# A change to a kernel

A Trainium2 kernel in Tile for eight cores. Each change is traced through the code before it is run; then its result is given, and at the end why.

## The inputs

From the reference program:

~~~python
kernel_name = 'mk_prb_d1_jaxref_r4_b1caac'
_drawn_inputs = setup_float32
def setup_float32(seed: int=0):
    np.random.seed(seed)
    _w = jnp.asarray
    def _L0_attn_setup():
        import jax, jax.numpy as jnp
        import numpy as np
        H = 16
        G = 16
        R = 4
        WIN = 64
        NEG = -1000000000.0
        key = jax.random.key(0)
        ks = jax.random.split(key, 9)
        dm, D = (256, 256 // H)
        s = 0.02
        return {'x': jax.random.normal(ks[0], (1, 512, dm), dtype=jnp.float32), 'Wq': jax.random.normal(ks[1], (dm, dm), dtype=jnp.float32) * s, 'Wk': jax.random.normal(ks[2], (dm, dm), dtype=jnp.float32) * s, 'Wv': jax.random.normal(ks[3], (dm, dm), dtype=jnp.float32) * s, 'Wo': jax.random.normal(ks[4], (dm, dm), dtype=jnp.float32) * s, 'Wck': jax.random.normal(ks[5], (G * D, D), dtype=jnp.float32) * s, 'Wcv': jax.random.normal(ks[6], (G * D, D), dtype=jnp.float32) * s, 'Wg': jax.random.normal(ks[7], (D, 3), dtype=jnp.float32) * s, 'bg': jnp.zeros((3,), dtype=jnp.float32)}
    _L0_attn_in = _L0_attn_setup()
    def _L0_ffn_setup():
        import jax, jax.numpy as jnp
        import numpy as np
        E = 8
        K = 2
        CAP_FACTOR = 1.0
        key = jax.random.key(0)
        k0, k1, k2, k3 = jax.random.split(key, 4)
        B, S, M, H = (4, 512, 256, 1024)
        x = jax.random.normal(k0, (B, S, M), jnp.float32)
        wg = jax.random.normal(k1, (M, E), jnp.float32) * 0.02
        w1 = jax.random.normal(k2, (E, M, H), jnp.float32) * 0.02
        b1 = jnp.zeros((E, H), jnp.float32)
        w2 = jax.random.normal(k3, (E, H, M), jnp.float32) * 0.02
        b2 = jnp.zeros((E, M), jnp.float32)
        return {'x': x, 'wg': wg, 'w1': w1, 'b1': b1, 'w2': w2, 'b2': b2}
    _L0_ffn_in = _L0_ffn_setup()
    _d = {'L0_attn_x': _L0_attn_in['x'], 'L0_attn_Wq': _L0_attn_in['Wq'], 'L0_attn_Wk': _L0_attn_in['Wk'], 'L0_attn_Wv': _L0_attn_in['Wv'], 'L0_attn_Wo': _L0_attn_in['Wo'], 'L0_attn_Wck': _L0_attn_in['Wck'], 'L0_attn_Wcv': _L0_attn_in['Wcv'], 'L0_attn_Wg': _L0_attn_in['Wg'], 'L0_attn_bg': _L0_attn_in['bg'], 'L0_ffn_wg': _L0_ffn_in['wg'], 'L0_ffn_w1': _L0_ffn_in['w1'], 'L0_ffn_b1': _L0_ffn_in['b1'], 'L0_ffn_w2': _L0_ffn_in['w2'], 'L0_ffn_b2': _L0_ffn_in['b2']}
    _x0 = _d['L0_attn_x']
    _d['L0_attn_x'] = jax.random.normal(jax.random.fold_in(jax.random.key(0), 1), (4, 2048, 256), dtype=_x0.dtype)
    del _x0
    return _d
def setup_float32(seed=0):
    import zlib
    import numpy as np
    out = dict(_drawn_inputs(seed))
    spreads = {'L0_attn_bg': (0.0, 0.8), 'L0_ffn_b1': (0.0, 0.8), 'L0_ffn_b2': (0.0, 0.53)}
    factors = {'L0_attn_Wq': 8.0,
     'L0_attn_Wk': 8.0,
     'L0_attn_Wv': 6.656,
     'L0_attn_Wo': 6.631,
     'L0_attn_Wck': 8.0,
     'L0_attn_Wcv': 8.0,
     'L0_attn_Wg': 8.0,
     'L0_ffn_w1': 3.087}
    for name, (base, spread) in spreads.items():
        noise = np.random.default_rng([zlib.crc32(name.encode()), seed]).standard_normal(out[name].shape)
        drawn = base * np.exp(spread * noise) if base else spread * noise
        out[name] = jnp.asarray(drawn.astype(out[name].dtype))
    for name, factor in factors.items():
        out[name] = (out[name] * factor).astype(out[name].dtype)
    return out
def setup_inputs():
    return {k: jnp.asarray(v).astype(jnp.bfloat16) for k, v in setup_float32(0).items()}
~~~

## The kernel

This version passes the check below. Parts that the changes do not touch are left out, as marked.

~~~python
import contextlib
import numpy as np
import ml_dtypes
import concourse.bass as bass
from concourse import mybir
from concourse.kernels.custom_comms import mesh as cc_mesh
F32 = mybir.dt.float32
BF = mybir.dt.bfloat16
U32 = mybir.dt.uint32
I32 = mybir.dt.int32
AF = mybir.ActivationFunctionType
OP = mybir.AluOpType
AX = mybir.AxisListType
T, DM, NH, G, NB = 2048, 256, 16, 16, 128
NT, NJ = 16, 4
NEG = -1.0e9
BIG = 1.0e9
NTOK, NTT = 1024, 8
NE, HID, NS = 8, 1024, 23
CAP = 2048.0
OVER = 300
RMAX = 1.0e28
WB = 2
VW = 288
CQ, CWG, CW3, CK, CV, NW = 0, 256, 264, 272, 528, 784
def input_shard_spec():
    return {"L0_attn_x": (("core_a", "core_b"), None, None)}
def _consts():
# ... lines 29 to 31 left out
    bf["mean"] = np.full((128, 128), 1.0 / 256.0)
    bf["mbd"] = p[:, None] // 16 == np.arange(8)[None, :]
    z = np.zeros((2, 128, 224))
    for r in range(4):
# ... lines 36 to 40 left out
    bf["epat"] = np.where((p[:, None] % 32 >= 16) & (s[None, :] // 16 == p[:, None] % 32 - 16), -BIG, 0.0)
    sl = np.arange(8)
    bf["mbk"] = p[:, None] // 16 % 4 == (sl // 2)[None, :]
    bf["m4"] = p[:, None] // 32 == np.arange(4)[None, :]
    bf["zlo"] = np.stack([p % 32 < 16, p % 32 >= 16], 1)
# ... lines 46 to 53 left out
    bf["iota"] = np.tile(np.arange(128)[None, :], (128, 1))
    bf["pidx"] = np.tile(p[:, None], (1, NS))
    bf["tidx"] = np.tile(np.repeat(np.arange(8), 2)[None, :], (128, 1))
    bf["m128"] = np.tile(128.0 * np.arange(24)[None, :], (128, 1))
    bf["lt8"] = np.tile((np.arange(8)[:, None] > np.arange(8)[None, :]).reshape(1, 64), (128, 1))
    bf["eye8"] = np.tile(np.eye(8).reshape(1, 64), (128, 1))
    rep = np.zeros((128, 128))
    for i in range(16):
        rep[i, p % 16 == i] = 1.0
    bf["rep"] = rep
    return bf
def _consts_h(hh):
# ... lines 66 to 88 left out
def _pack(bf):
    offs, cols = {}, 0
    for k, a in bf.items():
        offs[k] = (cols, a.shape[1])
        cols += a.shape[1]
    blob = np.zeros((128, cols), dtype=ml_dtypes.bfloat16)
    for k, a in bf.items():
        blob[:, offs[k][0] : offs[k][0] + offs[k][1]] = np.asarray(a, dtype=np.float32).astype(ml_dtypes.bfloat16)
    return blob, offs, cols
def _order_weights():
    w = np.zeros((64, 8 * 8), dtype=ml_dtypes.bfloat16)
    for c in range(8):
        for m in range(8):
            key = (c // 2, 2 * m + c % 2)
            for r in range(8):
                for m2 in range(8):
                    w[r * 8 + m2, c * 8 + m] = (r // 2, 2 * m2 + r % 2) < key
    return w
def kernel(tc, ins, outs):
    nc = tc.nc
    V, S, PE, PO, SY = nc.vector, nc.scalar, nc.tensor, nc.gpsimd, nc.sync
# ... lines 110 to 117 left out
    with contextlib.ExitStack() as es:
        cp = es.enter_context(tc.sbuf_pool(name="const", bufs=1))
# ... lines 120 to 123 left out
        ps_m = es.enter_context(tc.psum_pool(name="ps_m", bufs=3))
        dr = es.enter_context(tc.tile_pool(name="dram", bufs=1, space=bass.MemoryType.DRAM))
        sp = es.enter_context(tc.sbuf_pool(name="setup", bufs=1))
# ... lines 127 to 129 left out
        xo = cp.tile([128, NTT, DM], BF, name="xo")
        xv = x_d[0].rearrange("(m u p) d -> u p m d", u=2, p=128)
        xs = {}
        def load_x(j, eng):
            xs[j] = sp.tile([128, 4, DM], BF, name="xs", tag="xs", bufs=2)
            eng.dma_start(out=xs[j][:], in_=x_d[0, 512 * j : 512 * (j + 1), :].rearrange("(n p) d -> p n d", p=128))
        load_x(0, S)
        SY.dma_start(out=xo[:], in_=xv[bass.ds(hh, 1)].rearrange("u p m d -> p (u m) d"))
        wall = sp.tile([128, 2, NW], BF, name="wall", tag="a4", bufs=1)
        S.dma_start(out=wall[:, :, CK : CK + 256], in_=ins["L0_attn_Wk"][:, :].rearrange("(k p) c -> p k c", p=128))
        cb = cp.tile([128, ncol], BF, name="cb")
        PO.dma_start(out=cb[:], in_=blob_d[:, :])
        def C(k):
            o, n = offs[k]
            return cb[:, o : o + n]
        load_x(1, SY)
        S.dma_start(out=wall[:, :, CQ : CQ + 256], in_=ins["L0_attn_Wq"][:, :].rearrange("(k p) c -> p k c", p=128))
        SY.dma_start(out=wall[:, :, CV : CV + 256], in_=ins["L0_attn_Wv"][:, :].rearrange("(k p) c -> p k c", p=128))
        S.dma_start(out=wall[:, :, CWG : CWG + 8], in_=ins["L0_ffn_wg"][:, :].rearrange("(k p) c -> p k c", p=128))
        chb = cp.tile([128, nch], BF, name="chb")
        SY.dma_start(out=chb[:], in_=blobh_d[:, bass.ds(hh * nch, nch)])
        def CH(k):
            o, n = offh[k]
            return chb[:, o : o + n]
        wct = sp.tile([16, 2, 16, 16], BF, name="wct")
        for i, nm in enumerate(("L0_attn_Wck", "L0_attn_Wcv")):
            PO.dma_start(out=wct[:, i], in_=ins[nm][:, :].rearrange("(g d) c -> d g c", d=16))
        wgt = cp.tile([16, 3], BF, name="wgt")
        PO.dma_start(out=wgt[:], in_=ins["L0_attn_Wg"][:, :])
        bg = cp.tile([1, 3], BF, name="bg")
        PO.dma_start(out=bg[:], in_=ins["L0_attn_bg"][:].unsqueeze(0))
        wo = cp.tile([128, 2, 256], BF, name="wo")
        S.dma_start(out=wo[:], in_=ins["L0_attn_Wo"][:, :].rearrange("(k p) c -> p k c", p=128))
        b1s = cp.tile([8, HID], BF, name="b1s")
        b2s = cp.tile([8, DM], BF, name="b2s")
        PO.dma_start(out=b1s[:], in_=ins["L0_ffn_b1"][:, :])
        PO.dma_start(out=b2s[:], in_=ins["L0_ffn_b2"][:, :])
        oww = cp.tile([64, 8], BF, name="oww")
        SY.dma_start(out=oww[:], in_=ow_d[:, bass.ds(pid * 8, 8)])
        ident = C("ident")
        mbd = C("mbd")
        ka = cp.tile([128, 4, 128 + T], BF, name="ka")
        vA = cp.tile([128, NT + 1, VW], BF, name="vA")
        vcA = cp.tile([128, VW], BF, name="vcA")
        kcbd = cp.tile([128, 4, 4, NB], BF, name="kcbd")
        qtm = cp.tile([128, NTT, NH, 16], BF, name="qtm")
        lgt = cp.tile([128, NTT, 11], F32, name="lgt")
        gtb = cp.tile([128, 3, NTT], F32, name="gtb")
        cmb = [cp.tile([128, 4, 128], BF, name=f"cmb{u}") for u in range(2)]
        rmx = cp.tile([128, 8], F32, name="rmx")
        om = [cp.tile([128, 4, 256], BF, name=f"om{u}") for u in range(2)]
        z0f = cp.tile([128, 2], F32, name="z0f")
        epsc = cp.tile([128, 1], F32, name="epsc")
        V.memset(epsc[:], 1e-5)
        PO.memset(vA[:, 0, :], 0.0)
        PO.memset(vA[:, 1:, 272:VW], 0.0)
# ... lines 186 to 189 left out
        mv = sp.tile([128, NT, 2], F32, name="mv")
        rs = sp.tile([128, NT], F32, name="rs")
        rsb = sp.tile([128, 2, NT], BF, name="rsb")
        mvo = cp.tile([128, NTT, 2], F32, name="mvo")
        rso = cp.tile([128, NTT], F32, name="rso")
        xT = {}
        def stats(src, dst, i):
            st = wp.tile([128, 6], F32, name="st", tag="st", bufs=4)
            V.bn_stats(st[:], src)
            V.bn_aggr(dst[:, i, :], st[:])
        def transpose4(src, key, ev=None):
            dst = xT[key] = sp.tile([128, 2, 512], BF, name="xT", tag="xT", bufs=3)
            tp = ps_m.tile([128, 2, 512], BF, name="tp", tag="m")
            for i in range(4):
                for k in range(2):
                    PE.transpose(tp[:, k, 128 * i : 128 * i + 128], src[:, i, 128 * k : 128 * k + 128], ident)
            if ev is None:
                S.activation(dst[:], tp[:], AF.Copy)
            else:
                V.tensor_copy(dst[:], tp[:])
        def rstd(dst, src, sl):
            S.activation(dst[:, sl], src[:, sl, 1], AF.Sqrt, bias=epsc[:])
            V.reciprocal(dst[:, sl], dst[:, sl])
        def xstat(j):
            if j >= 2:
                load_x(j, SY)
            for i in range(4):
                stats(xs[j][:, i, :], mv, 4 * j + i)
            sl = slice(4 * j, 4 * j + 4)
            rstd(rs, mv, sl)
            V.tensor_copy(rsb[:, 0, sl], rs[:, sl])
            V.tensor_tensor(rsb[:, 1, sl], rs[:, sl], rsb[:, 0, sl], OP.subtract)
            dm = wp.tile([128, 2, 2], F32, name="dm", tag="dm", bufs=2)
            dr_ = wp.tile([128, 2], F32, name="dr_", tag="dr_", bufs=2)
            mvv = mv[:, sl, :].rearrange("p (m u) c -> p u m c", u=2)
            rsv = rs[:, sl].rearrange("p (m u) -> p u m", u=2)
            osl = slice(2 * j, 2 * j + 2)
            V.tensor_tensor(dr_[:], rsv[:, 1], rsv[:, 0], OP.subtract)
            V.scalar_tensor_tensor(rso[:, osl], dr_[:], z0f[:, 1:2], rsv[:, 0], OP.mult, OP.add)
            V.tensor_tensor(dm[:], mvv[:, 1], mvv[:, 0], OP.subtract)
            V.scalar_tensor_tensor(mvo[:, osl, :], dm[:], z0f[:, 1:2], mvv[:, 0], OP.mult, OP.add)
        V.tensor_copy(z0f[:, 0:1], CH("z0"))
        V.tensor_copy(z0f[:, 1:2], CH("hv"))
        whl = [sp.tile([128, 2, n], BF, name=f"whl{u}") for u, n in enumerate((NW, CV))]
        def centre(c0, n):
            pwm = ps_m.tile([128, 512], F32, name="pwm", tag="m")
            for k in range(2):
                PE.matmul(pwm[:, 0:n], C("mean"), wall[:, k, c0 : c0 + n], start=(k == 0), stop=(k == 1))
            wcen = sp.tile([128, 2, 512], F32, name="wcen", tag="kkB", bufs=1)
            V.tensor_tensor(wcen[:, :, 0:n], wall[:, :, c0 : c0 + n],
                            pwm[:, 0:n].unsqueeze(1).to_broadcast([128, 2, n]), OP.subtract)
            V.tensor_copy(whl[0][:, :, c0 : c0 + n], wcen[:, :, 0:n])
            nl = 256 if c0 == CK else n
            PO.tensor_tensor(whl[1][:, :, c0 : c0 + nl], wcen[:, :, 0:nl], whl[0][:, :, c0 : c0 + nl], OP.subtract)
# ... lines 244 to 248 left out
        wav = sp.tile([128, 2, 16], F32, name="wav")
        wavb = sp.tile([128, 2, 16], BF, name="wavb")
        wavT = sp.tile([16, 256], BF, name="wavT")
        V.tensor_reduce(wav[:], wall[:, :, CQ : CQ + 256].rearrange("p k (h d) -> p k d h", d=16), AX.X, OP.add)
        V.tensor_scalar(wavb[:], wav[:], 1.0 / 16.0, None, OP.mult)
        tpw = ps_m.tile([128, 1024], BF, name="tpw", tag="m")
# ... lines 255 to 257 left out
        pw3 = ps_m.tile([128, 512], F32, name="pw3", tag="m")
# ... lines 259 to 264 left out
        bdk = sp.tile([128, 16, 8, 16], BF, name="bdk", tag="bdk", bufs=1)
        bdv = sp.tile([128, 16, 8, 16], BF, name="bdv", tag="a4", bufs=1)
        pwc = ps_m.tile([128, 2, 256], F32, name="pwc", tag="m")
        for i in range(2):
            PE.matmul(pwc[:, i, :], C("rep")[0:16, :], wct[:, i].rearrange("p g c -> p (g c)"), start=True, stop=True)
        wc8 = sp.tile([128, 2, 16, 16], BF, name="wc8")
        S.activation(wc8[:].rearrange("p i g c -> p i (g c)"), pwc[:], AF.Copy)
        mbf = sp.tile([128, 2, 8], F32, name="mbf")
        V.tensor_copy(mbf[:, 0], C("mbk"))
        V.tensor_copy(mbf[:, 1], mbd)
        for i, dst in enumerate((bdk, bdv)):
            for h in range(8):
                S.activation(dst[:, :, h, :], wc8[:, i], AF.Copy, scale=mbf[:, i, h : h + 1])
        for u in range(2):
            V.tensor_copy(cmb[u][:].rearrange("p a b -> p (a b)"), CH("cm1t"))
        zlf = cp.tile([128, 2], F32, name="zlf")
        V.tensor_copy(zlf[:], C("zlo"))
        parf = cp.tile([128, 2], F32, name="parf")
        V.tensor_copy(parf[:], C("par"))
        kmx = cp.tile([8, NJ], F32, name="kmx")
        qmx = cp.tile([128, 2], F32, name="qmx")
        kq = cp.tile([128, 2, 2], BF, name="kq")
        V.memset(kq[:], 0.0)
        shift = cp.tile([128, 2], F32, name="shift")
        def qproj(m):
            pq = ps_m.tile([128, 512], F32, name="pq", tag="m")
            ops = [(u, k) for u in range(2) for k in range(2)]
            for ix, (u, k) in enumerate(ops):
                PE.matmul(pq[:, 0:267], xT[f"o{m // 4}"][:, k, 128 * (m % 4) : 128 * (m % 4) + 128], whl[u][:, k, 0:267],
                          start=(ix == 0), stop=(ix == 3))
            S.activation(qtm[:, m].rearrange("p h d -> p (h d)"), pq[:, 0:256], AF.Copy, scale=rso[:, m : m + 1])
            V.tensor_scalar(lgt[:, m, :], pq[:, 256:267], rso[:, m : m + 1], None, OP.mult)
        def qbound(g, late_=False):
            sq = sp.tile([128, 4, NH, 16], BF, name="sqq", tag="s2", bufs=2)
            src = qtm[:, 4 * g : 4 * g + 4]
            if late_:
                PO.tensor_tensor(sq[:], src, src, OP.mult)
            else:
                S.activation(sq[:], src, AF.Square)
            q2 = sp.tile([128, 64], F32, name="q2n", tag="q2n", bufs=1)
            V.tensor_reduce(q2[:], sq[:].rearrange("p i h d -> p (i h) d"), AX.X, OP.add)
            V.tensor_reduce(qmx[:, g : g + 1], q2[:], AX.X, OP.max)
        def kshift(g):
            V.tensor_copy(kq[:, g, 0:1], qmx[:, g : g + 1])
            kmm = cp.tile([8, 1], F32, name=f"kmm{g}")
            V.tensor_reduce(kmm[:], kmx[:, 0 : 2 * g + 2], AX.X, OP.max)
            V.tensor_copy(kq[0:8, g, 1:2], kmm[:])
            tk = ps_m.tile([128, 1024], BF, name="tk", tag="m")
            for u in range(2):
                PE.transpose(tk[0:1, 128 * u : 128 * u + 128], kq[:, g, u : u + 1], ident)
            mm2 = cp.tile([1, 2], F32, name=f"mm2{g}")
            V.tensor_reduce(mm2[:], tk[0:1, 0:256].rearrange("p (a b) -> p a b", a=2), AX.X, OP.max)
            ms = cp.tile([1, 1], F32, name=f"ms{g}")
            V.tensor_tensor(ms[:], mm2[:, 0:1], mm2[:, 1:2], OP.add)
            V.tensor_scalar(ms[:], ms[:], 0.125 * 1.03, -70.0, OP.mult, OP.add)
            msb = cp.tile([1, 1], BF, name=f"msb{g}")
            V.tensor_scalar(msb[:], ms[:], 1.01, 0.0, OP.mult, OP.max)
            psh = ps_m.tile([128, 512], F32, name="psh", tag="m")
# ... lines 323 to 325 left out
        def kprep(j, late_):
            pr_ = ps_m.tile([128, 512], F32, name="prr", tag="m")
            for i in range(4):
                for u in range(2):
                    PE.matmul(pr_[:, 128 * i : 128 * i + 128],
                              rsb[:, u, 4 * j + i : 4 * j + i + 1].to_broadcast([128, 128]), ident,
                              start=(u == 0), stop=(u == 1))
            rb = sp.tile([128, 512], F32, name="rb", tag="rb", bufs=2)
            if late_:
                V.tensor_copy(rb[:], pr_[:])
            else:
                S.activation(rb[:], pr_[:], AF.Copy)
            yield 600, 0
            H = j // 2
            if j % 2 == 0:
                if H == 0:
                    kTt[H] = wp.tile([128, 2, 2, 1024], BF, name="kkA", tag="cq", bufs=1)
                else:
                    kTt[H] = sp.tile([128, 2, 2, 1024], BF, name="kkB", tag="kkB", bufs=1)
                vTt[H] = sp.tile([128, 2, 1024], BF, name=f"vT{H}", tag=f"vT{H}", bufs=1)
            js = slice(512 * (j % 2), 512 * (j % 2) + 512)
            kT, klo = kTt[H][:, 0, :, js], kTt[H][:, 1, :, js]
            for o in range(2):
                pm = ps_m.tile([128, 512], F32, name="pm", tag="m")
                for ix in range(4):
                    u, k = ix // 2, ix % 2
                    PE.matmul(pm[:], whl[u][:, k, CK + 128 * o : CK + 128 * o + 128], xT[j][:, k, :],
                              start=(ix == 0), stop=(ix == 3))
                kt32 = sp.tile([128, 512], F32, name="kt32", tag="kt", bufs=2)
                V.tensor_tensor(kt32[:], pm[:], rb[:], OP.mult)
                V.tensor_copy(kT[:, o, :], kt32[:])
                PO.tensor_tensor(klo[:, o, :], kt32[:], kT[:, o, :], OP.subtract)
                for h in range(8):
                    hd = 8 * o + h
                    SY.dma_start(
                        out=ka[32 * (hd % 4) : 32 * (hd % 4) + 16, hd // 4, 128 + 512 * j : 640 + 512 * j],
                        in_=kT[16 * h : 16 * h + 16, o, :])
                yield 1100, 1000
            sq = sp.tile([128, 2, 512], BF, name="sqk", tag="s2", bufs=2)
            S.activation(sq[:], kT, AF.Square)
            yield 0, 2000
            km2 = cp.tile([8, 2], F32, name=f"km2{j}")
            for o in range(2):
                nrm = ps_m.tile([128, 512], F32, name="nrm", tag="m")
                PE.matmul(nrm[0:8, :], mbd, sq[:, o], start=True, stop=True)
                V.tensor_reduce(km2[:, o : o + 1], nrm[0:8, :], AX.X, OP.max)
            V.tensor_reduce(kmx[:, j : j + 1], km2[:], AX.X, OP.max)
            yield 500, 1000
        def onehot(H):
            dst = ka[:, :, 128 + 1024 * H : 1152 + 1024 * H].rearrange("p q (a b) -> p q a b", b=256)
            src = C("epat").unsqueeze(1).unsqueeze(1).to_broadcast([128, 4, 4, 256])
            if H == 0:
                S.activation(dst, src, AF.Copy)
            else:
                V.tensor_copy(dst, src)
        def vprep(j, late_):
            vT = vTt[j // 2][:, :, 512 * (j % 2) : 512 * (j % 2) + 512]
            vtm = sp.tile([128, 4, 256], BF, name="vtm", tag="s2", bufs=2)
            for i2 in range(2):
                pm = ps_m.tile([128, 2, 256], F32, name="pmv", tag="m")
                for i in range(2):
                    tt = 4 * j + 2 * i2 + i
                    for k in range(2):
                        PE.matmul(pm[:, i, :], xT[j][:, k, 128 * (tt % 4) : 128 * (tt % 4) + 128],
                                  whl[0][:, k, CV : CV + 256], start=(k == 0), stop=(k == 1))
                t0 = 4 * j + 2 * i2
                if late_:
                    V.tensor_tensor(vtm[:, 2 * i2 : 2 * i2 + 2], pm[:],
                                    rs[:, t0 : t0 + 2].unsqueeze(2).to_broadcast([128, 2, 256]), OP.mult)
                else:
                    for i in range(2):
                        S.activation(vtm[:, 2 * i2 + i], pm[:, i], AF.Copy, scale=rs[:, t0 + i : t0 + i + 1])
                PO.tensor_copy(vA[:, 1 + t0 : 3 + t0, 0:272].rearrange("p a (h e) -> p a h e", e=17)[:, :, :, 0:16],
                               vtm[:, 2 * i2 : 2 * i2 + 2].rearrange("p i (h d) -> p i h d", d=16))
                yield 550, 1500
            tp = ps_m.tile([128, 2, 512], BF, name="vtp", tag="m")
            for i in range(4):
                for o in range(2):
                    PE.transpose(tp[:, o, 128 * i : 128 * i + 128], vtm[:, i, 128 * o : 128 * o + 128], ident)
            if late_:
                V.tensor_copy(vT, tp[:])
            else:
                S.activation(vT, tp[:], AF.Copy)
            yield 550, 1500
        def compress(b0_, n, kT, klo, vT):
            bs = slice(b0_, b0_ + n)
            hi = sp.tile([128, 2, 2, n], BF, name="kchi", tag="kchi", bufs=1)
            lo = sp.tile([128, 2, 2, n], BF, name="kclo", tag="kclo", bufs=1)
            for q2_ in range(2):
                pk = [ps_m.tile([128, 512], F32, name="pk", tag="m") for _ in range(2)]
                for g in range(16):
                    for u, src in enumerate((kT, klo)):
                        for hf in range(2):
                            hs = slice(64 * hf, 64 * hf + 64)
                            PE.matmul(pk[hf][:, 0:n], bdk[hs, g].rearrange("p a b -> p (a b)"),
                                      src[hs, q2_, :].rearrange("p (n g) -> p g n", g=16)[:, g, :],
                                      start=(g + u == 0), stop=(g + u == 16), skip_group_check=True)
                for hf in range(2):
# ... lines 424 to 433 left out
            pm = ps_m.tile([128, 512], F32, name="pmc", tag="m")
            for o in range(2):
                for g in range(16):
                    PE.matmul(pm[bs, 128 * o : 128 * o + 128],
                              vT[:, o, :].rearrange("p (n g) -> p g n", g=16)[:, g, :],
                              bdv[:, g].rearrange("p a b -> p (a b)"), start=(g == 0), stop=(g == 15))
                yield 1100, 300
            V.tensor_copy(vcA[bs, 0:272].rearrange("p (h e) -> p h e", e=17)[:, :, 0:16],
                          pm[bs, 0:256].rearrange("p (h d) -> p h d", d=16))
        def drain(gen):
            for _ in gen:
                pass
        def masks(g, quad, res, kept=None):
            def new(pool, shape, dt, name, **kw):
                if kept is None:
                    return pool.tile(shape, dt, name=name, **kw)
                if pool is ps_m:
                    return kept["tp"] if dt == BF else kept["s"]
                if name not in kept:
                    pool, tag, bufs = {"q2": (sp, "s2", 2), "cmt": (sp, "s2", 2), "qa": (sp, "kkB", 1)}.get(name, (pool, None, 0))
                    if tag:
                        kw = {"tag": tag, "bufs": bufs}
                    kept[name] = pool.tile(shape, dt, name=name, **kw)
                return kept[name]
# ... lines 458 to 464 left out
            for i in range(4):
                PE.transpose(tp[:, 128 * i : 128 * i + 128], qq[:, i].rearrange("p a b -> p (a b)"), ident)
            ev = (lambda o_, i_: S.activation(o_, i_, AF.Copy)) if (g, quad) == (0, 0) else V.tensor_copy
            ev(q2[:], tp[:, 0:512])
            yield 300, 1300
# ... lines 470 to 474 left out
            for i in range(4):
# ... lines 476 to 483 left out
                for r in range(4):
                    V.max(mx[:, r, :], sc[:, r, 0:n])
                dst = cq[:, i, 0 : m + 1, :, 16:32]
                V.tensor_tensor(dst, sc[:, :, 0:n].rearrange("p r (a b) -> p a r b", b=16),
                                mx[:, :, 3:4].unsqueeze(1).to_broadcast([128, m + 1, 4, 16]), OP.is_lt)
                nd = cm[:, i].rearrange("p (r z) -> p r z", z=32)[:, :, 31]
# ... lines 490 to 513 left out
            for a in range(0, len(todo), 8):
                ch = todo[a : a + 8]
                tp = new(ps_m, [128, 1024], BF, "qap", tag="m")
                for ix, (c, i, P) in enumerate(ch):
                    PE.transpose(tp[:, 128 * ix : 128 * ix + 128], cq[:, i, P].rearrange("p a b -> p (a b)"), ident)
                ev(qa[:, ch[0][0] : ch[0][0] + 128 * len(ch)], tp[:, 0 : 128 * len(ch)])
# ... lines 520 to 523 left out
        def split_keys(g, quad):
            kzt[(g, quad)] = []
            for a in range(2):
                t = sp.tile([128, T], BF, name="kz", tag=(("a4", "bdk"), ("vT0", "vT1"))[quad % 2][a], bufs=1)
                V.tensor_scalar(t[:], ka[:, quad, 128:], parf[:, a : a + 1], None, OP.mult)
                kzt[(g, quad)].append(t)
        def local_keys(g, quad):
            t = wp.tile([128, 1024], BF, name="kl", tag="kl", bufs=2)
            PO.dma_start(out=t[:], in_=ka[:, quad, bass.ds(hp_ * 128 + 1024 * g, 1024)])
            klt2[(g, quad)] = t
            if g:
                split_keys(g, quad)
        vlt = {}
        def local_vals(g):
            t = wp.tile([128, 8, VW], BF, name="vl", tag="vl", bufs=1)
            PO.dma_start(out=t[:], in_=vA[:, bass.ds(hp_ + 8 * g, 8), :])
            vlt[g] = t
        def jobs(g, quad, ops):
# ... lines 542 to 547 left out
            J = []
            def get(key, pool, name, tag):
                if key not in st:
                    st[key] = pool.tile([128, 512], F32, name=name, tag=tag)
                return st[key]
            def comp(a):
                def sc():
                    t = st["c", a] = ps_s.tile([128, 2, 512], F32, name="sct", tag="s")
# ... lines 556 to 568 left out
                def ex():
                    p = st["pc", a] = pp.tile([128, 2, 512], BF, name="pc", tag="pt", bufs=4)
                    S.activation(p[0 : nb - 1], st["c", a][0 : nb - 1], AF.Exp, scale=0.25)
                def post():
                    if a == 0:
                        return
                    oc = ps_m.tile([128, 512], F32, name="oc", tag="m")
                    for r in range(4):
                        h = 4 * quad + r
                        PE.matmul(oc[32 * r : 32 * r + 32, :], vcA[0 : nb - 1, 17 * h : 17 * h + 32],
                                  st["pc", r // 2][0 : nb - 1, r % 2, :], start=True, stop=True, skip_group_check=True)
                    st["ob", 0] = wp.tile([128, 512], BF, name="osb", tag="osb", bufs=4)
                    V.tensor_copy(st["ob", 0][:], oc[:])
                return sc, ex, post, 2, 1000
            def halo(a):
                def sc():
                    t = st["h", a] = ps_s.tile([128, 2, 512], F32, name="slh", tag="s")
                    for i in range(4):
                        for a_ in range(2):
                            r = 2 * a + a_
                            PE.matmul(t[:, a_, 32 * i : 32 * i + 32], kl[32 * r : 32 * r + 16, 256 * i : 256 * i + 128],
                                      q2[32 * r : 32 * r + 16, 128 * i : 128 * i + 32], start=True, stop=True,
                                      skip_group_check=True)
                def ex():
                    if a == 0:
                        st["plh"] = pp.tile([128, 4, 128], BF, name="plh", tag="plh", bufs=1)
                    plh = st["plh"]
                    S.activation(plh[:, 2 * a : 2 * a + 2], st["h", a][:, :, 0:128], AF.Exp, scale=0.25, bias=sh)
                    if a == 1:
                        PO.tensor_tensor(plh[:].rearrange("p a (i c) -> p (a i) c", c=32),
                                         plh[:].rearrange("p a (i c) -> p (a i) c", c=32),
                                         lmask[:, 128:160].unsqueeze(1).to_broadcast([128, 16, 32]), OP.mult)
                return sc, ex, (lambda: None), 1, 250
            def own(a):
                def sc():
                    t = st["o", a] = ps_s.tile([128, 2, 512], F32, name="slo", tag="s")
                    for i in range(4):
                        for a_ in range(2):
                            r = 2 * a + a_
                            PE.matmul(t[:, a_, 128 * i : 128 * i + 128],
                                      kl[32 * r : 32 * r + 16, 256 * i + 128 : 256 * i + 256],
                                      q2[32 * r : 32 * r + 16, 128 * i : 128 * i + 128], start=True, stop=True,
                                      skip_group_check=True)
                def ex():
                    pl = st["pl", a] = pp.tile([128, 2, 512], BF, name="pl", tag="pl", bufs=2)
                    S.activation(pl[:], st["o", a][:], AF.Exp, scale=0.25, bias=sh)
                    (V if a else PO).tensor_tensor(pl[:].rearrange("p a (i c) -> p (a i) c", c=128),
                                     pl[:].rearrange("p a (i c) -> p (a i) c", c=128),
                                     lmask[:, 0:128].unsqueeze(1).to_broadcast([128, 8, 128]), OP.mult)
                def post():
                    if a == 0:
                        return
                    ol = ps_m.tile([128, 512], F32, name="ol", tag="m")
# ... lines 622 to 632 left out
                    st["ob", 2] = wp.tile([128, 512], BF, name="osb", tag="osb", bufs=4)
# ... lines 634 to 638 left out
            def sel(ui, a):
                u = units[ui]
                def sc():
                    ss = st["s", a] = ps_s.tile([128, 2, 512], F32, name="ss", tag="s")
                    for kt, c0 in u:
                        P = kt // 2
# ... lines 645 to 660 left out
                def ex():
                    pt = st["pt", ui, a] = pp.tile([128, 2, 512], BF, name="pt", tag="pt", bufs=4)
                    S.activation(pt[:], st["s", a][:], AF.Exp, scale=0.25, bias=sh)
                def post():
                    if a == 0:
                        return
                    if ui == 0:
                        st["os"] = ps_o.tile([128, 512], F32, name="os", tag="o")
                    os_ = st["os"]
                    for kt, c0 in u:
                        P = kt // 2
# ... lines 672 to 678 left out
                    if ui == len(units) - 1:
                        st["ob", 1] = wp.tile([128, 512], BF, name="osb", tag="osb", bufs=4)
# ... lines 681 to 687 left out
        def norm(g, quad, osb):
            yield 0, 1300
            tpa = ps_m.tile([128, 2, 4, 4, 32], BF, name="tpa", tag="m")
# ... lines 691 to 693 left out
            lz = wp.tile([128, 3, 4, 4], F32, name="lz", tag="lz", bufs=2)
            rc = wp.tile([128, 3, 4, 4], F32, name="rc", tag="rc", bufs=2)
            cf = wp.tile([128, 3, 4, 4], F32, name="cf", tag="cf", bufs=2)
            pr = wp.tile([128, 3, 16, 16], F32, name="pr", tag="pr", bufs=1)
            def half(tp, b0_, n):
                bsl = slice(b0_, b0_ + n)
                V.tensor_scalar(lz[:, bsl], tp[:, :, :, :, 16], 1e-35, None, OP.max)
                V.reciprocal(rc[:, bsl], lz[:, bsl])
                V.tensor_tensor(cf[:, bsl], rc[:, bsl],
                                gtb[:, bsl, 4 * g : 4 * g + 4].unsqueeze(3).to_broadcast([128, n, 4, 4]), OP.mult)
                V.tensor_tensor(pr[:, bsl].rearrange("p b i d -> p (b i) d"),
                                tp[:].rearrange("p b i r c -> p (b i r) c")[:, :, 0:16],
                                cf[:, bsl].rearrange("p b i r -> p (b i r)").unsqueeze(2).to_broadcast([128, 16 * n, 16]),
                                OP.mult)
            half(tpa, 0, 2)
            yield 600, 500
            tpb = ps_m.tile([128, 1, 4, 4, 32], BF, name="tpb", tag="m")
# ... lines 711 to 726 left out
        def flag(g):
            fm = cp.tile([128, 1], F32, name=f"fm{g}")
            fb_ = cp.tile([128, 1], BF, name=f"fb{g}")
            fi = cp.tile([1, 1], I32, name=f"fi{g}")
            V.tensor_reduce(fm[:], rmx[:, 4 * g : 4 * g + 4], AX.X, OP.max)
            V.tensor_scalar(fb_[:], fm[:], RMAX, None, OP.is_gt)
            pf = ps_m.tile([128, 512], F32, name="pf", tag="m")
            PE.matmul(pf[0:1, 0:1], fb_[:], C("ones")[:, 0:1], start=True, stop=True)
            V.tensor_copy(fi[:], pf[0:1, 0:1])
            lflag[g] = fi
        def exact(g):
            hb = sp.tile([128, 4, 128], BF, name="hb", tag="oa", bufs=1)
            zn = cp.tile([128, 1], F32, name=f"zn{g}")
# ... lines 740 to 744 left out
            vl = sp.tile([128, 2, VW], BF, name="vlx", tag="xT", bufs=3)
            kl = sp.tile([128, 1024], BF, name="klx", tag="rb", bufs=2)
            p = sp.tile([128, 1024], BF, name="px", tag="xs", bufs=2)
            pt = sp.tile([128, 1024], BF, name="ptx", tag="xs", bufs=2)
            rc = sp.tile([128, 3, 4, 4], F32, name="rcx", tag="kt", bufs=2)
            pr = sp.tile([128, 3, 4, 16], F32, name="prx", tag="kt", bufs=2)
            mx = sp.tile([128, 8], F32, name="mxx", tag="gm", bufs=1)
            ts = ps_s.tile([128, 2, 512], F32, name="sx", tag="s")
            tp = ps_m.tile([128, 1024], BF, name="tpx", tag="m")
# ... lines 754 to 771 left out
            for quad in range(4):
# ... lines 773 to 776 left out
                for i in range(4):
# ... lines 778 to 780 left out
                    for r in range(4):
# ... lines 782 to 784 left out
                        def mm(o, l, rh, st_, sp_):
                            PE.matmul(o, l, rh, start=st_, stop=sp_, skip_group_check=True)
                        n = 16 * (m + 1)
                        def fc(c, w):
                            mm(ts[:, 0, 0:n], q2[rr, tc_], kcbd[rr, quad, r, 0:n], True, False)
                            mm(ts[:, 0, n - 16 : n], ident, CH("cdiag"), False, True)
                        soft(fc, [n], lambda c, pts: mm(po[:, 0, r, 0:17], pts[0][0:n], vcA[0:n, hc], True, True))
                        def fs(c, w):
                            for P in range(2 * c, min(2 * c + 2, m + 1)):
                                c0 = pos[P] + 128 * (i - max(0, P - 4 * g))
                                o0 = 256 * (P % 2)
                                mm(ts[:, 0, o0 : o0 + 256], qa[rr, c0 : c0 + 128],
                                   ka[rr, quad, 128 + 256 * P : 384 + 256 * P], True, m > 0)
                            if m == 0:
                                mm(ts[:, 0, 0:128], CH("caus"), ident, False, True)
                        def ps1(c, pts):
                            for ix, x in enumerate(pts):
                                kt = 4 * c + ix
                                mm(po[:, 1, r, 0:17], x, vA[:, 1 + kt, hc], kt == 0, kt == 2 * m + 1)
                        soft(fs, [min(512, 256 * (m + 1) - 512 * c) for c in range(m // 2 + 1)], ps1)
                        def fl(c, w):
                            mm(ts[:, 0, 0:256], q2[r16, tc_], kl[r16, 256 * i : 256 * i + 256], True, False)
                            for u, x in enumerate((1 if m == 0 else 0, 2)):
                                mm(ts[:, 0, 128 * u : 128 * u + 128], hb[:, x], ident, False, True)
                        def pl1(c, pts):
                            for u in range(2):
                                mm(po[:, 2, r, 0:17], pts[u], vl[:, u, hc], u == 0, u == 1)
                        soft(fl, [256], pl1)
                    V.reciprocal(rc[:, :, 0], po[:, :, :, 16])
                    V.tensor_tensor(rc[:, :, 0], rc[:, :, 0], gtb[:, :, m : m + 1].to_broadcast([128, 3, 4]), OP.mult)
                    if m == 0:
# ... lines 816 to 823 left out
        def guard(g, then=None):
            with tc.If(fvs[g] > 0):
                exact(g)
                if then:
                    then()
        g2 = cp.tile([128, NTT, 2], F32, name="g2")
        slu = cp.tile([128, NTT, 2], U32, name="slu")
        tei = cp.tile([128, NS], I32, name="tei")
        ixu = cp.tile([128, NS], U32, name="ixu")
        pb1 = cp.tile([128, 8, NS], F32, name="pb1")
        ohe = cp.tile([8, 2, NS], BF, name="ohe")
        xnd = dr.tile([NTOK, DM], BF, name="xnd")
        yd = dr.tile([NS * 128, DM], BF, name="yd")
        cnt_d = dr.tile([8, 16], BF, name="cnt_d")
        cnta_d = dr.tile([64, 16], BF, name="cnta_d")
        def gates(g):
            bgp = ps_m.tile([128, 512], F32, name="bgp", tag="m")
            PE.matmul(bgp[:, 0:3], C("ones")[0:1, :], bg[:], start=True, stop=True)
            bgs = sp.tile([128, 3], F32, name="bgs", tag="bgs", bufs=1)
            V.tensor_copy(bgs[:], bgp[:, 0:3])
            gt = sp.tile([128, 4, 3], F32, name="gt", tag="gt", bufs=1)
            gm = sp.tile([128, 4], F32, name="gm", tag="gm", bufs=1)
# ... lines 846 to 850 left out
            V.tensor_reduce(gm[:], gt[:], AX.X, OP.add)
            V.reciprocal(gm[:], gm[:])
            V.tensor_tensor(gtb[:, :, ms].rearrange("p b m -> p m b"), gt[:], gm[:].unsqueeze(2).to_broadcast([128, 4, 3]), OP.mult)
        rt = {}
        def routing():
            xno = sp.tile([128, NTT, DM], BF, name="xno", tag="vT0", bufs=1)
# ... lines 857 to 859 left out
            lm8 = sp.tile([128, NTT, 8], F32, name="lm8")
            li8 = sp.tile([128, NTT, 8], U32, name="li8")
# ... lines 862 to 864 left out
            lif = sp.tile([128, NTT, 2], F32, name="lif")
            V.tensor_copy(lif[:], li8[:, :, 0:2])
            mk = sp.tile([128, NTT, 2, 8], BF, name="mk")
            V.tensor_tensor(mk[:], lif[:].unsqueeze(3).to_broadcast([128, NTT, 2, 8]),
                            C("iota")[:, 0:8].unsqueeze(1).unsqueeze(1).to_broadcast([128, NTT, 2, 8]), OP.is_equal)
            gx = sp.tile([128, NTT], F32, name="gx")
            gd = sp.tile([128, NTT], F32, name="gd")
            V.tensor_tensor(gx[:], lm8[:, :, 1], lm8[:, :, 0], OP.subtract)
            S.activation(gx[:], gx[:], AF.Exp)
            V.tensor_scalar(gd[:], gx[:], 1.0, None, OP.add)
            V.reciprocal(g2[:, :, 0], gd[:])
            V.tensor_tensor(g2[:, :, 1], gx[:], g2[:, :, 0], OP.mult)
            yield 0, 6000
            mkf = mk[:].rearrange("p a b c -> p (a b c)")
            prk = ps_m.tile([128, 512], F32, name="prk", tag="m")
# ... lines 880 to 884 left out
            rk = sp.tile([128, 2, NTT, 2, 8], F32, name="rk")
            V.tensor_copy(rk[:].rearrange("p u a b c -> p (u a b c)"), prk[:, 0:256])
            ctm = sp.tile([128, NTT, 16], BF, name="ctm")
# ... lines 888 to 890 left out
            ct = sp.tile([128, 2, 8], F32, name="ct")
            V.tensor_reduce(ct[:].rearrange("p a b -> p (a b)"), prk[:, 256:384].rearrange("p (a c) -> p c a", c=16), AX.X, OP.add)
            ctt = sp.tile([128, 8], F32, name="ctt")
            V.tensor_tensor(ctt[:], ct[:, 0], ct[:, 1], OP.add)
            c88 = sp.tile([128, 8, 8], F32, name="c88")
            V.tensor_tensor(c88[:], ctt[:].unsqueeze(2).to_broadcast([128, 8, 8]),
                            C("m128")[:, 0:8].unsqueeze(1).to_broadcast([128, 8, 8]), OP.is_gt)
            ntl = sp.tile([128, 8], F32, name="ntl")
# ... lines 899 to 901 left out
            be = sp.tile([128, 2, 8], F32, name="be")
            V.tensor_reduce(be[:, 0], c88[:], AX.X, OP.add)
            V.tensor_tensor(be[:, 1], be[:, 0], ntl[:], OP.add)
            ofs = sp.tile([128, 2, 8], F32, name="ofs")
            V.tensor_scalar(ofs[:, 0], be[:, 0], 128.0, None, OP.mult)
            V.tensor_tensor(ofs[:, 1], ofs[:, 0], ct[:, 0], OP.add)
            tmk = sp.tile([128, NTT, 2, 8], F32, name="tmk")
            rt.update(rk=rk, tmk=tmk, mk=mk)
            slot = sp.tile([128, NTT, 2], F32, name="slot")
# ... lines 911 to 914 left out
            t24 = sp.tile([128, NS, 8], BF, name="t24")
            V.tensor_tensor(t24[:], C("iota")[:, 0:NS].unsqueeze(2).to_broadcast([128, NS, 8]),
                            be[:, 1].unsqueeze(1).to_broadcast([128, NS, 8]), OP.is_ge)
            tef = sp.tile([128, NS], F32, name="tef")
# ... lines 919 to 921 left out
            bed = sp.tile([8, 2, 8], F32, name="bed")
            V.tensor_tensor(bed[:], be[0:8], ident[0:8, 0:8].unsqueeze(1).to_broadcast([8, 2, 8]), OP.mult)
            bes = sp.tile([8, 2], F32, name="bes")
# ... lines 925 to 928 left out
            NK = NTT * 2
            slf = slot[:].rearrange("p a b -> p (a b)")
            sb_ = sp.tile([128, NK, NS], BF, name="sb_")
            V.tensor_tensor(sb_[:, :, 0 : NS - 1], slf.unsqueeze(2).to_broadcast([128, NK, NS - 1]),
                            C("m128")[:, 1:NS].unsqueeze(1).to_broadcast([128, NK, NS - 1]), OP.is_ge)
            sbi = sp.tile([128, NK], F32, name="sbi")
            V.tensor_reduce(sbi[:], sb_[:, :, 0 : NS - 1], AX.X, OP.add)
            sab = sp.tile([128, NK], BF, name="sab")
            V.scalar_tensor_tensor(sab[:], sbi[:], -128.0, slf, OP.mult, OP.add)
            pix = ps_m.tile([128, 2, NS], F32, name="pix", tag="m")
            ob = sp.tile([128, NK, 2, NS], BF, name="ob")
# ... lines 940 to 943 left out
            for i4 in range(0, NK, 4):
                oa = sp.tile([128, 4, 128], BF, name="oa", tag="oa", bufs=1)
# ... lines 946 to 951 left out
            ixf = sp.tile([128, 2, NS], F32, name="ixf")
            V.tensor_copy(ixf[:], pix[:])
            V.scalar_tensor_tensor(ixu[:], ixf[:, 1], 128.0, ixf[:, 0], OP.mult, OP.add)
        def capacity():
            rk, tmk, mk = rt["rk"], rt["tmk"], rt["mk"]
            cc_mesh.tile_mesh_allgather_device(tc, cnta_d[:], cnt_d[:], replica_groups=[list(range(8))])
            cnta = sp.tile([64, 16], BF, name="cnta")
            SY.dma_start(out=cnta[:], in_=cnta_d[:])
            yield 0, 16000
            gof = ps_m.tile([128, NTT, 2, 8], F32, name="gof", tag="m")
# ... lines 962 to 967 left out
            posn = sp.tile([128, NTT, 2], F32, name="posn")
# ... lines 969 to 972 left out
        def gather(t):
            xg = wp.tile([128, DM], BF, name="xg", tag="xg", bufs=2)
            PO.indirect_dma_start(xg[:], None, xnd[:], bass.IndirectOffsetOnAxis(ap=ixu[:, t : t + 1], axis=0))
            return xg
        def xgt(xg):
            tp = ps_m.tile([128, 1024], BF, name="xgt", tag="m")
            for k in range(2):
                PE.transpose(tp[:, 128 * k : 128 * k + 128], xg[:, 128 * k : 128 * k + 128], ident)
            xgT = wp.tile([128, 2, 128], BF, name="xgT", tag="xgT", bufs=2)
            V.tensor_copy(xgT[:].rearrange("p a b -> p (a b)"), tp[:, 0:256])
            return xgT
        def ffn_y(t, eo_, hs_, part):
            w2t = wts[t, 1]
            if part == 0:
                py = pys[t] = ps_m.tile([128, 512], F32, name="py", tag="m")
# ... lines 988 to 993 left out
            ys = wp.tile([128, DM], BF, name="ys", tag="ys", bufs=2)
# ... lines 995 to 998 left out
        def load_w(t, u):
            ev = SY.value_load(tei[0:1, t : t + 1], min_val=0, max_val=7)
            w = wp.tile([128, 2, HID] if u == 0 else [128, 8, DM], BF, name=f"w{u + 1}t", tag=f"w{u + 1}t", bufs=WB)
            SY.dma_start(out=w[:], in_=ins[f"L0_ffn_w{u + 1}"][bass.ds(ev, 1)].rearrange("e (k p) c -> p (e k) c", p=128))
            wts[t, u] = w
        def ffn_all():
# ... lines 1005 to 1011 left out
            for t in range(NS):
                w1t = wts[t, 0]
                eo_ = None
                hs_ = wp.tile([128, 8, 128], BF, name="hs_", tag="hs_", bufs=2)
                for hf in range(2):
                    ph = ps_m.tile([128, 4, 128], F32, name="ph", tag="m")
                    hr = wp.tile([128, 4, 128], BF, name="hr", tag="hr", bufs=2)
# ... lines 1019 to 1047 left out
        def late_combine():
            for i in range(4, NTT):
                combine(i)
                yield 0, 2500
        def combine(i):
            xm = xo
            ygs = []
            for k in range(2):
                yg = wp.tile([128, DM], BF, name="yg", tag="yg", bufs=4)
                PO.indirect_dma_start(yg[:], None, yd[:], bass.IndirectOffsetOnAxis(ap=slu[:, i, k : k + 1], axis=0))
                ygs.append(yg)
            acc = wp.tile([128, DM], F32, name="acc", tag="acc", bufs=2)
            V.scalar_tensor_tensor(acc[:], ygs[0][:], g2[:, i, 0:1], xo[:, i, :], OP.mult, OP.add)
            V.scalar_tensor_tensor(xm[:, i, :], ygs[1][:], g2[:, i, 1:2], acc[:], OP.mult, OP.add)
        outv = out.rearrange("b (m u p) d -> p b u m d", u=2, p=128)
        def project(g, kept=None):
            kept = {} if kept is None else kept
            if "ot" not in kept:
                kept["ot"] = sp.tile([128, 2, 4, 128], BF, name="ot", tag="xT", bufs=3)
                kept["mine"] = [wp.tile([128, 2, 256], BF, name="mine", tag="mine", bufs=2) for _ in range(2)]
            ot = kept["ot"]
            tp = ps_m.tile([128, 2, 4, 128], BF, name="otp", tag="m")
# ... lines 1070 to 1074 left out
            for i2 in range(2):
                pw = ps_m.tile([128, 2, 256], F32, name="pw", tag="m")
# ... lines 1077 to 1082 left out
        def exchange(g, kept):
            for i2 in range(2):
                m0 = 4 * g + 2 * i2
                mine = kept["mine"][i2]
                every = (sp, wp)[i2].tile([128, 8, 512], BF, name="every", tag=("kkB", "cq")[i2], bufs=1)
                cc_mesh.tile_mesh_allgather_device(tc, every[:], mine[:].rearrange("p a b -> p (a b)"),
                                                   "R P F -> S P R F", replica_groups=[list(range(8))])
                for r in range(8):
                    (S if r % 2 == 0 and g == 1 else SY).dma_start(
                        out=outv[:, r // 2, r % 2, m0 : m0 + 2, :],
                        in_=every[:, r, :].rearrange("p (m d) -> p m d", d=256))
        def finish(g):
            kept = {}
            yield from project(g, kept)
            exchange(g, kept)
# ... lines 1098 to 1102 left out
        first = []
# ... lines 1104 to 1122 left out
            def __init__(self, gen):
                self.gen, self.ok, self.done = gen, 0.0, False
            def step(self):
                try:
                    cost, lat = next(self.gen)
                except StopIteration:
                    self.done = True
                    return
                clk["pe"] += cost
                self.ok = clk["pe"] + lat
        streams = []
        def add(gen, front=False):
            st = Stream(gen)
            st.ok = clk["pe"]
            streams.insert(0, st) if front else streams.append(st)
            return st
        def fill(until):
            while clk["pe"] < until:
                live = [t for t in streams if not t.done and t.ok <= clk["pe"]]
                if not live:
                    break
                live[0].step()
            streams[:] = [t for t in streams if not t.done]
        def finish_stream(t):
            while not t.done:
                clk["pe"] = max(clk["pe"], t.ok)
                t.step()
# ... lines 1150 to 1173 left out
        def bg_moe():
            yield from routing()
            qbound(1, True)
            gates(1)
            flags.add("q")
            add(bg_ffn())
        def bg_ffn():
            pb = ps_m.tile([128, 8, NS], F32, name="pb", tag="m")
            for hc in range(8):
                PE.matmul(pb[:, hc, :], b1s[:, 128 * hc : 128 * hc + 128], ohe[:, 0, :], start=True, stop=True)
            V.tensor_copy(pb1[:], pb[:])
            yield 500, 500
            add(capacity(), True)
            yield from ffn_all()
        seq = [(g, q) for g in range(2) for q in range(4)]
        ops = {(0, 0): first}
        pend = []
        def flush(k):
            while pend and pend[0][0] <= k:
                pend.pop(0)[1]()
# ... lines 1194 to 1197 left out
        with tc.manual_schedule(engines={mybir.EngineType.PE, mybir.EngineType.Activation}):
            for ix, (g, q) in enumerate(seq):
# ... lines 1200 to 1219 left out
                J = jobs(g, q, res[0])
                for jn, (sc, ex, post, lag, cost) in enumerate(J):
                    if ix + 1 < 8 and seq[ix + 1] == (1, 0) and "prepk" in flags and "q" in flags and mask_s is None:
                        local_keys(1, 0)
# ... lines 1224 to 1245 left out
~~~

## The check

Each version is built for the chip and then run in the instruction-level simulator with its race detector on. The run must end, and the outputs must be finite and agree with the reference within bounds. A version can fail by a data race, a semaphore race, a deadlock, NaN or inf, wrong values, a read of memory that it has not written, or a refusal by the build. The simulator fills memory that was never written with NaN and refuses most reads of bytes that still belong to an earlier tile. Tile gives a tile its slot at its first write; tiles of one tag take their slots in the order in which the code first writes them, while other ready work may be reordered; a deadlock over slots is found when the kernel is built. The race detector takes semaphore waits and drains, with what follows from them, as order. Queue order serves between TensorE's matmuls and transposes, except in the row-tile case below; on another engine it does not order a compute instruction's write after an earlier compute instruction's read, whatever the distance. It also counts as data races, when nothing orders them, two engines on one PSUM bank and 32-partition quadrant, reads included; two matmuls from different row tiles of one tiling mode into one bank and quadrant; and two Pool instructions in which different Q7 cores both read or both write the same 16 partitions, the cores being counted from each operand's start partition. A wait on an engine's compute instruction covers its earlier compute instructions. Most reads of SBUF or PSUM bytes last written under another tensor's name are refused, padding included.

## Change 1, to the kernel above

~~~diff
--- before.py
+++ after.py
@@ -208,8 +208,7 @@
             else:
                 V.tensor_copy(dst[:], tp[:])
         def rstd(dst, src, sl):
-            S.activation(dst[:, sl], src[:, sl, 1], AF.Sqrt, bias=epsc[:])
-            V.reciprocal(dst[:, sl], dst[:, sl])
+            PO.tensor_scalar(dst[:, sl], src[:, sl, 1], 1e-5, -0.5, OP.add, OP.pow)
         def xstat(j):
             if j >= 2:
                 load_x(j, SY)
@@ -262,19 +261,6 @@
         V.tensor_copy(wall[:, :, CW3 : CW3 + 3], pw3[:, 0:16].rearrange("p (k c) -> p k c", c=8)[:, :, 0:3])
         centre(0, CK)
         transpose4(xo[:, 0:4], "o0")
-        bdk = sp.tile([128, 16, 8, 16], BF, name="bdk", tag="bdk", bufs=1)
-        bdv = sp.tile([128, 16, 8, 16], BF, name="bdv", tag="a4", bufs=1)
-        pwc = ps_m.tile([128, 2, 256], F32, name="pwc", tag="m")
-        for i in range(2):
-            PE.matmul(pwc[:, i, :], C("rep")[0:16, :], wct[:, i].rearrange("p g c -> p (g c)"), start=True, stop=True)
-        wc8 = sp.tile([128, 2, 16, 16], BF, name="wc8")
-        S.activation(wc8[:].rearrange("p i g c -> p i (g c)"), pwc[:], AF.Copy)
-        mbf = sp.tile([128, 2, 8], F32, name="mbf")
-        V.tensor_copy(mbf[:, 0], C("mbk"))
-        V.tensor_copy(mbf[:, 1], mbd)
-        for i, dst in enumerate((bdk, bdv)):
-            for h in range(8):
-                S.activation(dst[:, :, h, :], wc8[:, i], AF.Copy, scale=mbf[:, i, h : h + 1])
         for u in range(2):
             V.tensor_copy(cmb[u][:].rearrange("p a b -> p (a b)"), CH("cm1t"))
         zlf = cp.tile([128, 2], F32, name="zlf")
@@ -375,7 +361,8 @@
             dst = ka[:, :, 128 + 1024 * H : 1152 + 1024 * H].rearrange("p q (a b) -> p q a b", b=256)
             src = C("epat").unsqueeze(1).unsqueeze(1).to_broadcast([128, 4, 4, 256])
             if H == 0:
-                S.activation(dst, src, AF.Copy)
+                for q_ in range(4):
+                    PO.tensor_copy(dst[:, q_], src[:, q_])
             else:
                 V.tensor_copy(dst, src)
         def vprep(j, late_):
@@ -1100,6 +1087,19 @@
         drain(kprep(1, False))
         for m in range(4):
             qproj(m)
+        bdk = sp.tile([128, 16, 8, 16], BF, name="bdk", tag="bdk", bufs=1)
+        bdv = sp.tile([128, 16, 8, 16], BF, name="bdv", tag="a4", bufs=1)
+        pwc = ps_m.tile([128, 2, 256], F32, name="pwc", tag="m")
+        for i in range(2):
+            PE.matmul(pwc[:, i, :], C("rep")[0:16, :], wct[:, i].rearrange("p g c -> p (g c)"), start=True, stop=True)
+        wc8 = sp.tile([128, 2, 16, 16], BF, name="wc8")
+        S.activation(wc8[:].rearrange("p i g c -> p i (g c)"), pwc[:], AF.Copy)
+        mbf = sp.tile([128, 2, 8], F32, name="mbf")
+        V.tensor_copy(mbf[:, 0], C("mbk"))
+        V.tensor_copy(mbf[:, 1], mbd)
+        for i, dst in enumerate((bdk, bdv)):
+            for h in range(8):
+                S.activation(dst[:, :, h, :], wc8[:, i], AF.Copy, scale=mbf[:, i, h : h + 1])
         first = []
         m00 = masks(0, 0, first)
         next(m00)
~~~

### Trace

1. The hunks, in order.
   - `rstd`: an ACT Sqrt with bias `epsc` plus a Vector reciprocal become one Pool `tensor_scalar` with `OP.add`, `OP.pow`. It touches `mv[:, sl, 1]` and `rs[:, sl]`, both F32 in SBUF.
   - The compression weight block is removed after `transpose4(xo[:, 0:4], "o0")`: `bdk` (tag "bdk"), `bdv` (tag "a4"), `pwc` (tag "m"), `wc8`, `mbf`.
   - `onehot(0)`: one ACT copy becomes four Pool copies into `ka`.
   - The removed block reappears unchanged after the `qproj` loop and before `first = []`.

2. `rstd` arithmetic. Old: `AF.Sqrt` of src + 1e-5, then reciprocal. New: (src + 1e-5) pow -0.5, the same function. With `j=0`, `sl` is 0:4; with `j=1`, 4:8; with `j=3`, 12:16. Can the base be zero or negative? `src` is field 1 of `V.bn_aggr(dst[:, i, :], st[:])`, a variance of 256 normal draws, near 1, and 1e-5 is added first. The result is about 1, finite, and stored in F32 as before.

3. Operand legality. `mv` comes from `sp.tile([128, NT, 2], F32)` and `rs` from `sp.tile([128, NT], F32)`: SBUF, so the Trainium skill's ban on GpSimd touching PSUM is not met. Input step is 2 floats, 8 bytes; output step is 1. Both start at partition 0 and have shape [128, 4]. Does Pool accept `OP.pow` in `tensor_scalar`? The Trainium skill does not say; it describes Pool's elementwise work as software on the Q7 cores, which gives no ground for a refusal. This stays a residual risk.

4. Neighbours of `rstd`. The producer is `V.bn_aggr`; the consumers include `V.tensor_copy(rsb[:, 0, sl], rs[:, sl])`, the `rsv` reads and later `vprep` scales. All are accesses to named tiles, so Tile places a Vector-to-Pool wait and a Pool-to-Vector wait. The in-place pair on `rs` is gone, and with it only the ACT-to-Vector wait that served the reciprocal. `V.memset(epsc[:], 1e-5)` still stands; whether a reader remains is in no printed line, and an unused written tile reads nothing stale.

5. `onehot(0)` shapes. `dst` is `ka[:, :, 128:1152]` viewed as [128, 4, 4, 256]; `src` is `epat` broadcast to that shape. For q_=0, `dst[:, 0]` is [128, 4, 256] over columns 128:1152 of quad 0; q_=1 and q_=2 take the same columns of their quads; q_=3 the last. The union equals the old ACT write. Values -1e9 and 0 are already bf16, so the copy changes nothing. The [128,4,256] source repeats with step 0, a read only.

6. Do the four Pool copies clash under the Q7 rule? Each starts at partition 0 in source and destination, so core k handles partitions 16k to 16k+15 every time; no different cores meet.

7. `onehot(0)` against the key DMAs. `kprep` writes `ka[32 * (hd % 4) : ... + 16, hd // 4, ...]` by `SY.dma_start` over the key rows. If a Pool copy landed after, keys would be lost. Both touch `ka` and overlap, so the tracked write-after-write keeps code order; moving the writer from ACT to Pool only changes which engine is waited on. The call site of `onehot(0)` is not printed, but the diff does not move it.

8. Moved block: who needs `bdk` and `bdv` first? Only `compress` reads them, `bdk[hs, g]` and `bdv[:, g]`. It takes `kT` and `vT` of 1024 columns, and `kTt[0]` holds the `kT` only after `kprep(0)` and `kprep(1)` have filled both `js` halves. `drain(kprep(1, False))` is printed just above the new position, with only `qproj` between. So a valid first `compress` lies below, and the closure variables are bound by then.

9. Slots. "a4" holds `wall`, then `bdv`, then `kz` from `split_keys`, reached through `local_keys(1, ...)`, well below. Any reader of `wall` already lay above the old `bdv`; the move only delays the takeover. "bdk" likewise goes to `kz` later. Between old and new positions, `kprep` and `qproj` use tags "m", "rb", "kt", "s2", "cq" and their own, no "a4" or "bdk". No deadlock cycle arises.

10. `pwc` on tag "m", 3 buffers: [128, 2, 256] F32 is 2048 bytes, one bank. Two matmuls with `start=True` fill disjoint halves; the Trainium skill states that the clear touches bits, not data, so half 0 survives. `wc8` reads it and releases the slot. The preceding `pq` tiles are evacuated by `S.activation` and `V.tensor_scalar`. `wct`, `mbd`, `C("mbk")` and `C("rep")` come from earlier loads.

11. Manual schedule: the block sits before `with tc.manual_schedule(...)`, so the fixed PE and ACT orders gain nothing; `xstat` inside it would lose ACT work only. Space is unchanged: same tiles and tags.

12. Weighing: no race, slot cycle, unwritten read or value change was found. The riskiest new access is Pool's `pow` write of `rs`, ordered by the tracked read in `V.tensor_copy(rsb[:, 0, sl], rs[:, sl])`; its opcode acceptance is the open point. The forecast is a pass.

Verdict before the run: it passes the check (chance of passing: 85 in 100).

### Result

The version was refused by the build.

~~~text
AssertionError: tensor_scalar on nc.gpsimd: op0=add and op1=pow must each be one of bypass, add, subtract, mult, max, min, is_equal, is_gt, is_ge, is_le, is_lt, the Pool engine's TENSOR_SCALAR op set (neuron-cc: NCC_IXCG966 "Instruction engine check failed (Pool)"; a bit-vector op pair is a Vector-engine-only form there, NCC_IBIR766). not_equal and the bit-vector ops run on nc.vector.tensor_scalar; divide, pow, mod and abs_max on neither engine's tensor_scalar
~~~

## Trying a fix

The message refuses a `tensor_scalar` on `nc.gpsimd` with op0=add and op1=pow. That is the line the change put in `rstd`: `PO.tensor_scalar(dst[:, sl], src[:, sl, 1], 1e-5, -0.5, OP.add, OP.pow)`. `add` is in the listed Pool set and `pow` is not. The message also says that pow runs on neither engine's `tensor_scalar`, so replacing `PO` by `V` would be refused too. No other printed line uses `OP.pow`. The repair has to supply 1/sqrt(variance + 1e-5) from operations that exist. Multiply and subtract steps on Pool would need a bound on the variance for every caller of `rstd`. The Sqrt activation with `epsc` and the Vector reciprocal need none, so this one line is undone; the later weight block and the Pool copies in `onehot` stay.

~~~diff
--- before.py
+++ after.py
@@ -209,5 +209,6 @@
                 V.tensor_copy(dst[:], tp[:])
         def rstd(dst, src, sl):
-            PO.tensor_scalar(dst[:, sl], src[:, sl, 1], 1e-5, -0.5, OP.add, OP.pow)
+            S.activation(dst[:, sl], src[:, sl, 1], AF.Sqrt, bias=epsc[:])
+            V.reciprocal(dst[:, sl], dst[:, sl])
         def xstat(j):
             if j >= 2:
~~~

The refused opcode is gone, and the two lines are those of the passing kernel, with `epsc` still written before them. No tile or slot is added. The remaining risk is in what the refusal hid: the four Pool copies into `ka` and the later first write of `bdk` and `bdv`. The copies use the same cores for the same partitions, and the printed readers of the weights lie below the block, so a pass is likely. Chance of passing: 88 in 100.

The patched version passed the check.

The run confirms that the `pow` line was the only refusal, and that the moved weights and the Pool copies in `onehot` pass the check with it gone; the patched version was not run on a chip. The patch cures the fault but gives up moving `rstd` to Pool. "the printed readers of the weights lie below the block" is false: the printed reader, `compress`, is defined above it, and its calls are in left-out lines.

## Why change 1 failed

An engine's `tensor_scalar` takes only operations from that engine's set, and both operations of the instruction must belong to it; the rule comes from the build's message. Before the change, `rstd` kept to it by using no such pair: an ACT Sqrt and a Vector reciprocal, the two operations that the Trainium skill's ScalarE page advises for a reciprocal square root, though that page puts the reciprocal first.

On a chip. The build refuses this version, so no program exists and nothing reaches a chip.

The trace in hindsight. Step 3 went wrong. It asked "Does Pool accept `OP.pow` in `tensor_scalar`?" and answered that software on the Q7 cores "gives no ground for a refusal". Finding no ground for a refusal was read as leave; step 12 named the open point and still forecast a pass. Memory, shapes and partitions were checked there, the op itself was not.

The printed code gave a warning. Its printed `tensor_scalar` calls use only mult, add, max and is_gt, all on Vector, and the passing kernel spends an ACT Sqrt and a Vector reciprocal where one `pow` would have done. That is a hint, not proof; the op set itself stands only in the message.

Step 4's claim that only the ACT-to-Vector wait went with the in-place pair is incomplete: the wait from `V.bn_aggr` to the ACT Sqrt went too. The moved `bdk` and `bdv` block and the four Pool copies in `onehot` stay in the patched version, which passed.

To carry over. When a change brings in a `tensor_scalar`, moves one to another engine or gives it a new op, check both ops against the set that the build allows for that engine: here `pow` is refused on Pool and on Vector alike, and finding no ground for a refusal is no evidence that an op builds.
